# A change to a kernel

A Trainium2 kernel in Tile. Each change is traced through the code before it is run; then its result is given, and at the end why.

## The inputs

From the reference program:

~~~python
kernel_name = 'mk_flamingo_gated_d1_seqx_r2_4d1db9'
~~~

The reference program's inputs, by name, type and shape:

~~~text
x: float32 [8, 512, 512]
ctx_1024: float32 [8, 512, 512]
g_xattn: float32 [1]
g_ffn: float32 [1]
L0_xattn_Wq: float32 [512, 512]
L0_xattn_bq: float32 [512]
L0_xattn_Wk: float32 [512, 512]
L0_xattn_bk: float32 [512]
L0_xattn_Wv: float32 [512, 512]
L0_xattn_bv: float32 [512]
L0_xattn_Wo: float32 [512, 512]
L0_xattn_bo: float32 [512]
L0_ffn_Wr: float32 [512, 8]
L0_ffn_br: float32 [8]
L0_ffn_W1: float32 [8, 512, 2048]
L0_ffn_b1: float32 [8, 2048]
L0_ffn_W2: float32 [8, 2048, 512]
L0_ffn_b2: float32 [8, 512]
~~~

## The kernel

This version passes the check below.

~~~python
from contextlib import ExitStack
import concourse.bass as bass
import concourse.tile as tile
from concourse import mybir
from concourse.masks import make_identity, make_upper_triangular
from concourse._compat import with_exitstack
F32 = mybir.dt.float32
I32 = mybir.dt.int32
AF = mybir.ActivationFunctionType
ALU = mybir.AluOpType
AX = mybir.AxisListType
PSUM = bass.MemoryType.PSUM
DRAM = bass.MemoryType.DRAM
P = 128
B, S, D = 8, 512, 512
NH, HD = 16, 32
DC = D // P
TT = S // P
NT = B * TT
E, HID = 8, 2048
HC = HID // P
CAP = 615
CAPP = 624
HALF = CAPP // 2
ROWS = [P, P, P, P, CAPP - 4 * P]
NST = len(ROWS)
EPS = 1e-5
SCALE = 1.0 / float(HD) ** 0.5
TOP_BIT = 29
@with_exitstack
def gated_block(ctx: ExitStack, tc: tile.TileContext, a: dict, out: bass.AP):
    nc = tc.nc
    const = ctx.enter_context(tc.tile_pool(name="const", bufs=1))
    keep = ctx.enter_context(tc.tile_pool(name="keep", bufs=1))
    dram = ctx.enter_context(tc.tile_pool(name="dram", bufs=1, space=DRAM))
    ident = const.tile([P, P], F32, name="ident")
    make_identity(nc, ident)
    nhalf = const.tile([P, TT], F32, name="nhalf")
    nc.gpsimd.memset(nhalf, -0.5)
    def rows_of(ap, n, name):
        t = const.tile([P, n], F32, name=name)
        nc.sync.dma_start(out=t, in_=ap.partition_broadcast(P))
        return t
    xb = [keep.tile([P, TT, D], F32, name=f"xb{b}") for b in range(B)]
    logits = keep.tile([P, E, NT], F32, name="logits")
    xn_rows = dram.tile([B * S, D], F32, name="xn_rows")
    eo_rows = dram.tile([E * CAPP, D], F32, name="eo_rows")
    def load_x(b):
        nc.sync.dma_start(out=xb[b], in_=a["x"][b].rearrange("(j p) d -> p j d", p=P))
    load_x(0)
    tg_x = rows_of(a["g_xattn"], 1, "tg_x")
    nc.scalar.activation(tg_x, tg_x, AF.Tanh)
    tg_f = rows_of(a["g_ffn"], 1, "tg_f")
    nc.scalar.activation(tg_f, tg_f, AF.Tanh)
    br_b = rows_of(a["br"], E, "br_b")
    wr = const.tile([P, DC, E], F32, name="wr")
    nc.sync.dma_start(out=wr, in_=a["Wr"].rearrange("(c p) e -> p c e", p=P))
    def layer_norm(pool, src, dst_of):
        mv = pool.tile([P, TT, 2], F32, name="mv")
        for j in range(TT):
            st = pool.tile([P, 6], F32, name="bnst")
            nc.vector.bn_stats(st, src[:, j, :])
            nc.vector.bn_aggr(mv[:, j, :], st)
        rstd = pool.tile([P, TT], F32, name="rstd")
        nc.vector.tensor_scalar(rstd, mv[:, :, 1], EPS, None, ALU.add)
        nc.gpsimd.tensor_tensor(rstd, rstd, nhalf, ALU.pow)
        for j in range(TT):
            dst = dst_of(j)
            nc.vector.tensor_scalar(
                dst, src[:, j, :], mv[:, j, 0:1], rstd[:, j : j + 1], ALU.subtract, ALU.mult
            )
            yield j, dst
    with ExitStack() as at:
        wts = at.enter_context(tc.tile_pool(name="wts", bufs=1))
        acts = at.enter_context(tc.tile_pool(name="acts", bufs=1))
        probs = at.enter_context(tc.tile_pool(name="probs", bufs=2))
        small = at.enter_context(tc.tile_pool(name="small", bufs=4))
        ps_s = at.enter_context(tc.tile_pool(name="ps_s", bufs=2, space=PSUM))
        ps_t = at.enter_context(tc.tile_pool(name="ps_t", bufs=2, space=PSUM))
        ps_o = at.enter_context(tc.tile_pool(name="ps_o", bufs=2, space=PSUM))
        ctx_t, xn_t, q_t, k_t, v_s, o_t = {}, {}, {}, {}, {}, {}
        def load_ctx(b):
            ctx_t[b] = acts.tile([P, DC, S], F32, tag="ctx_t", name=f"ctx_t{b}")
            nc.sync.dma_start(out=ctx_t[b], in_=a["ctx_t"][b].rearrange("(c p) s -> p c s", p=P))
        w = {}
        def load_w(n):
            w[n] = wts.tile([P, DC, D], F32, name=f"w{n}")
            nc.sync.dma_start(out=w[n], in_=a[f"W{n}_t"].rearrange("(c p) o -> p c o", p=P))
        load_w("q")
        load_ctx(0)
        load_w("k")
        bq = wts.tile([P, DC], F32, name="bq")
        nc.sync.dma_start(out=bq, in_=a["bq_t"])
        bk = wts.tile([P, DC], F32, name="bk")
        nc.sync.dma_start(out=bk, in_=a["bk_t"])
        load_w("v")
        bv_b = wts.tile([P, D], F32, name="bv_b")
        nc.sync.dma_start(out=bv_b, in_=a["bv"].partition_broadcast(P))
        load_w("o")
        bo_b = wts.tile([P, D], F32, name="bo_b")
        nc.sync.dma_start(out=bo_b, in_=a["bo"].partition_broadcast(P))
        nc.vector.tensor_scalar(bo_b, bo_b, tg_x, None, ALU.mult)
        def transposed(src, dst):
            pt = ps_t.tile([P, DC, P], F32, tag="pt", name="pt")
            for c in range(DC):
                nc.tensor.transpose(pt[:, c, :], src[:, c * P : (c + 1) * P], ident)
            return pt, dst
        def ln1(b):
            xn_t[b] = acts.tile([P, DC, S], F32, tag="xn_t", name=f"xn_t{b}")
            def row(j):
                return probs.tile([P, D], F32, tag="xn", name="xn")
            for j, xn in layer_norm(small, xb[b], row):
                pt, dst = transposed(xn, xn_t[b][:, :, j * P : (j + 1) * P])
                nc.vector.tensor_copy(dst, pt)
        def qk(b):
            q_t[b] = acts.tile([P, DC, S], F32, tag="q_t", name=f"q_t{b}")
            k_t[b] = acts.tile([P, DC, S], F32, tag="k_t", name=f"k_t{b}")
            for c2 in range(DC // 2):
                for wt, src, dst, bias in ((w["q"], xn_t[b], q_t[b], bq), (w["k"], ctx_t[b], k_t[b], bk)):
                    ps = ps_s.tile([P, 2, S], F32, tag="ps", name="ps_qk")
                    for i in range(2):
                        c = 2 * c2 + i
                        for ic in range(DC):
                            nc.tensor.matmul(
                                ps[:, i, :],
                                lhsT=wt[:, ic, c * P : (c + 1) * P],
                                rhs=src[:, ic, :],
                                start=(ic == 0),
                                stop=(ic == DC - 1),
                            )
                        if i == 0:
                            nc.scalar.activation(dst[:, c, :], ps[:, i, :], AF.Identity, bias=bias[:, c : c + 1])
                        else:
                            nc.vector.tensor_scalar(dst[:, c, :], ps[:, i, :], bias[:, c : c + 1], None, ALU.add)
        def vv(b):
            v_s[b] = acts.tile([P, TT, D], F32, tag="v_s", name=f"v_s{b}")
            for j2 in range(TT // 2):
                ps = ps_s.tile([P, 2, S], F32, tag="ps", name="ps_v")
                for i in range(2):
                    j = 2 * j2 + i
                    for ic in range(DC):
                        nc.tensor.matmul(
                            ps[:, i, :],
                            lhsT=ctx_t[b][:, ic, j * P : (j + 1) * P],
                            rhs=w["v"][:, ic, :],
                            start=(ic == 0),
                            stop=(ic == DC - 1),
                        )
                    nc.vector.tensor_tensor(v_s[b][:, j, :], ps[:, i, :], bv_b, ALU.add)
        p_sb, p_t, po = {}, {}, {}
        def scores(u):
            b, hp, qc = u
            c, off = hp // 2, (hp % 2) * 64
            ps = ps_s.tile([P, 2, S], F32, tag="ps", name="ps_s")
            for i in range(2):
                r = slice(off + i * HD, off + (i + 1) * HD)
                nc.tensor.matmul(
                    ps[:, i, :],
                    lhsT=q_t[b][r, c, qc * P : (qc + 1) * P],
                    rhs=k_t[b][r, c, :],
                    start=True,
                    stop=True,
                )
            nm = small.tile([P, 2], F32, name="nm")
            nc.vector.tensor_reduce(nm, ps, AX.X, ALU.max)
            nc.vector.tensor_scalar(nm, nm, -SCALE, None, ALU.mult)
            pr = probs.tile([P, 2, S], F32, tag="pr", name="pr")
            rs = small.tile([P, 2], F32, name="rs")
            for i in range(2):
                nc.scalar.activation(
                    pr[:, i, :], ps[:, i, :], AF.Exp, bias=nm[:, i : i + 1], scale=SCALE, accum_out=rs[:, i : i + 1]
                )
            nc.vector.reciprocal(rs, rs)
            for i in range(2):
                nc.vector.tensor_scalar(pr[:, i, :], pr[:, i, :], rs[:, i : i + 1], None, ALU.mult)
            p_sb[u] = pr
        def transposes(u):
            b, hp, qc = u
            if qc == 0:
                p_t[b, hp] = [probs.tile([P, TT, S], F32, tag=f"p_t{i}", name=f"p_t{i}", bufs=1) for i in range(2)]
            pr = p_sb.pop(u)
            for i in range(2):
                pt, dst = transposed(pr[:, i, :], p_t[b, hp][i][:, :, qc * P : (qc + 1) * P])
                if i == 0:
                    nc.vector.tensor_copy(dst, pt)
                else:
                    nc.scalar.copy(dst, pt)
        def weighted(b, hp):
            c, off = hp // 2, (hp % 2) * 64
            if hp == 0:
                o_t[b] = acts.tile([P, DC, S], F32, tag="o_t", name=f"o_t{b}")
            if hp % 2 == 0:
                po[b] = ps_o.tile([P, S], F32, tag="po", name="po")
            pts = p_t.pop((b, hp))
            for i in range(2):
                h = 2 * hp + i
                for kc in range(TT):
                    nc.tensor.matmul(
                        po[b][off + i * HD : off + (i + 1) * HD, :],
                        lhsT=v_s[b][:, kc, h * HD : (h + 1) * HD],
                        rhs=pts[i][:, kc, :],
                        start=(kc == 0),
                        stop=(kc == TT - 1),
                    )
            if hp % 2 == 1:
                nc.vector.tensor_copy(o_t[b][:, c, :], po[b])
        def finish(b):
            for j2 in range(TT // 2):
                ps = ps_s.tile([P, 2, S], F32, tag="ps", name="ps_y")
                for i in range(2):
                    j = 2 * j2 + i
                    nc.gpsimd.tensor_tensor(xb[b][:, j, :], xb[b][:, j, :], bo_b, ALU.add)
                    for ic in range(DC):
                        nc.tensor.matmul(
                            ps[:, i, :],
                            lhsT=o_t[b][:, ic, j * P : (j + 1) * P],
                            rhs=w["o"][:, ic, :],
                            start=(ic == 0),
                            stop=(ic == DC - 1),
                        )
                    nc.vector.scalar_tensor_tensor(
                        xb[b][:, j, :], ps[:, i, :], tg_x, xb[b][:, j, :], ALU.mult, ALU.add
                    )
            def row(j):
                return probs.tile([P, D], F32, tag="xn", name="xn2")
            for j, xn in layer_norm(small, xb[b], row):
                t = b * TT + j
                nc.sync.dma_start(out=xn_rows[t * P : (t + 1) * P, :], in_=xn)
                xt = probs.tile([P, DC, P], F32, tag="xn2_t", name="xn2_t")
                pt, dst = transposed(xn, xt)
                nc.scalar.copy(dst, pt)
                pl = ps_t.tile([P, E], F32, tag="pt", name="pl")
                for c in range(DC):
                    nc.tensor.matmul(pl, lhsT=xt[:, c, :], rhs=wr[:, c, :], start=(c == 0), stop=(c == DC - 1))
                nc.vector.tensor_tensor(logits[:, :, t], pl, br_b, ALU.add)
        units = [(b, hp, qc) for b in range(B) for hp in range(NH // 2) for qc in range(TT)]
        ln1(0)
        qk(0)
        scores(units[0])
        vv(0)
        for n, u in enumerate(units):
            b, hp, qc = u
            if n + 1 < len(units):
                nxt = units[n + 1]
                if nxt[0] != b:
                    qk(b + 1)
                scores(nxt)
            if qc == 0 and n:
                prev = units[n - 1]
                weighted(prev[0], prev[1])
                if prev[0] != b:
                    vv(b)
                    finish(b - 1)
            transposes(u)
            if b + 1 < B and hp == 2 and qc == 0:
                load_x(b + 1)
                load_ctx(b + 1)
            if b + 1 < B and hp == 5 and qc == 0:
                ln1(b + 1)
        weighted(B - 1, NH // 2 - 1)
        finish(B - 1)
    rt = ctx.enter_context(tc.tile_pool(name="rt", bufs=1))
    wp = ctx.enter_context(tc.tile_pool(name="wp", bufs=3))
    hot = ctx.enter_context(tc.tile_pool(name="hot", bufs=2))
    ex = ctx.enter_context(tc.tile_pool(name="ex", bufs=2))
    ps_h = ctx.enter_context(tc.tile_pool(name="ps_h", bufs=3, space=PSUM))
    ps_a = ctx.enter_context(tc.tile_pool(name="ps_a", bufs=1, space=PSUM))
    full = [P, E, NT]
    def over_e(t):
        return t.unsqueeze(1).to_broadcast(full)
    def over_t(t):
        return t.unsqueeze(2).to_broadcast(full)
    def by_token(t):
        return t.rearrange("p e t -> p t e")
    def flat(t):
        return t.rearrange("p e t -> p (e t)")
    def rtile(name, shape=None, dt=F32):
        return rt.tile(full if shape is None else shape, dt, name=name)
    tt, stt, ts = nc.vector.tensor_tensor, nc.vector.scalar_tensor_tensor, nc.vector.tensor_scalar
    ones = rtile("ones", [P, P])
    nc.gpsimd.memset(ones, 1.0)
    before = rtile("before", [P, P])
    make_upper_triangular(nc, before, val=1.0, diag=False)
    e_m8 = rtile("e_m8")
    nc.gpsimd.iota(
        e_m8, [[1, E], [0, NT]], base=-E, channel_multiplier=0, allow_small_or_imprecise_dtypes=True
    )
    e_row = rtile("e_row")
    nc.gpsimd.iota(
        e_row, [[CAPP, E], [0, NT]], base=0, channel_multiplier=0, allow_small_or_imprecise_dtypes=True
    )
    tok = rtile("tok", [P, NT])
    nc.gpsimd.iota(tok, [[P, NT]], base=0, channel_multiplier=1, allow_small_or_imprecise_dtypes=True)
    lane = rtile("lane", [P, P])
    nc.gpsimd.iota(lane, [[1, P]], base=0, channel_multiplier=0, allow_small_or_imprecise_dtypes=True)
    tile_no = rtile("tile_no", [P, NST])
    nc.gpsimd.iota(tile_no, [[1, NST]], base=1, channel_multiplier=0, allow_small_or_imprecise_dtypes=True)
    carry = rtile("carry")
    nc.gpsimd.memset(carry, 1.0)
    nc.gpsimd.memset(carry[:, :, 0:1], 0.0)
    bits = rtile("bits", [P, TOP_BIT + 1], I32)
    for i in range(TOP_BIT + 1):
        nc.gpsimd.memset(bits[:, i : i + 1], 1 << i)
    b1 = rtile("b1", [P, E * HC])
    nc.sync.dma_start(out=b1, in_=a["b1_t"])
    mx = rtile("mx", [P, NT])
    nc.vector.tensor_reduce(mx, by_token(logits), AX.X, ALU.max)
    pr = rtile("pr_r")
    tt(pr, logits, over_e(mx), ALU.subtract)
    nc.scalar.activation(pr, pr, AF.Exp)
    sm = rtile("sm", [P, NT])
    nc.vector.tensor_reduce(sm, by_token(pr), AX.X, ALU.add)
    nc.vector.reciprocal(sm, sm)
    tt(pr, pr, over_e(sm), ALU.mult)
    def largest(p, k):
        m = rtile(f"m{k}", [P, NT])
        nc.vector.tensor_reduce(m, by_token(p), AX.X, ALU.max)
        oh = rtile(f"oh{k}")
        tt(oh, p, over_e(m), ALU.is_equal)
        stt(flat(oh), flat(oh), -float(E), flat(e_m8), ALU.mult, ALU.add)
        first = rtile(f"first{k}", [P, NT])
        nc.vector.tensor_reduce(first, by_token(oh), AX.X, ALU.min)
        ts(first, first, float(E), None, ALU.add)
        tt(oh, e_m8, over_e(first), ALU.is_equal)
        return m, oh
    m0, oh0 = largest(pr, 0)
    rest = rtile("rest")
    stt(flat(rest), flat(oh0), -2.0, flat(pr), ALU.mult, ALU.add)
    m1, oh1 = largest(rest, 1)
    gate = rtile("gate")
    chosen = rtile("chosen")
    tt(chosen, oh0, oh1, ALU.add)
    tt(gate, pr, chosen, ALU.mult)
    stt(flat(gate), flat(chosen), -1.0, flat(gate), ALU.add, ALU.add)
    hits = rtile("hits")
    def total(mask, name):
        part = rt.tile([P, E], F32, tag="part", name="part")
        nc.vector.tensor_reduce(part, mask, AX.X, ALU.add)
        ps = ps_h.tile([P, E], F32, tag="ph", name=name)
        nc.tensor.matmul(ps, lhsT=ones, rhs=part, start=True, stop=True)
        return ps
    thr = rtile("thr", [P, E], I32)
    nc.vector.memset(thr, 0)
    cand = rtile("cand", [P, E], I32)
    inc = rtile("inc", [P, E], I32)
    for i in range(TOP_BIT, -1, -1):
        tt(cand, thr, bits[:, i : i + 1].to_broadcast([P, E]), ALU.bitwise_or)
        tt(hits, gate, over_t(cand.bitcast(F32)), ALU.is_ge)
        cnt = total(hits, "cnt")
        ts(inc, cnt, float(CAP), float(1 << i), ALU.is_ge, ALU.mult)
        tt(thr, thr, inc, ALU.bitwise_or)
    def places(mask, dst):
        ps = ps_h.tile([P, 2, E * NT], F32, tag="ph", name="places")
        nc.tensor.matmul(ps[:, 0, :], lhsT=before, rhs=flat(mask), start=True, stop=True)
        nc.tensor.matmul(ps[:, 1, :], lhsT=ones, rhs=flat(mask), start=True, stop=True)
        tot = rt.tile([P, E * NT], F32, tag="tot", name="tot")
        nc.vector.tensor_copy(tot, ps[:, 1, :])
        run = rt.tile([P, E * NT], F32, tag="run", name="run")
        nc.vector.tensor_tensor_scan(run, flat(carry), tot, 0.0, ALU.mult, ALU.add)
        tt(run, run, tot, ALU.subtract)
        tt(flat(dst), ps[:, 0, :], run, ALU.add)
    sel = rtile("sel")
    ties = rtile("ties")
    pos = rtile("pos")
    need = rtile("need", [P, E])
    tt(sel, gate, over_t(thr.bitcast(F32)), ALU.is_gt)
    tt(ties, gate, over_t(thr.bitcast(F32)), ALU.is_equal)
    above = total(sel, "above")
    ts(need, above, -1.0, float(CAP), ALU.mult, ALU.add)
    places(ties, pos)
    tt(hits, pos, over_t(need), ALU.is_lt)
    tt(ties, ties, hits, ALU.mult)
    tt(sel, sel, ties, ALU.add)
    places(sel, pos)
    pos_i = rtile("pos_i", dt=I32)
    nc.vector.tensor_copy(pos_i, pos)
    lo_i = rtile("lo_i", dt=I32)
    ts(lo_i, pos_i, P - 1, None, ALU.bitwise_and)
    ts(pos_i, pos_i, 7, None, ALU.logical_shift_right)
    lo = rtile("lo")
    nc.vector.tensor_copy(lo, lo_i)
    hi = rtile("hi")
    nc.vector.tensor_copy(hi, pos_i)
    stt(flat(hi), flat(hi), 1.0, flat(sel), ALU.add, ALU.mult)
    slots = rtile("slots", [P, E, NST], I32)
    def slot_tokens(e):
        by_tile = hot.tile([P, NT, NST], F32, tag="by_tile", name="by_tile")
        tt(
            by_tile,
            hi[:, e, :].unsqueeze(2).to_broadcast([P, NT, NST]),
            tile_no.unsqueeze(1).to_broadcast([P, NT, NST]),
            ALU.is_equal,
        )
        tt(by_tile, by_tile, tok.unsqueeze(2).to_broadcast([P, NT, NST]), ALU.mult)
        ps = ps_h.tile([P, NST], F32, tag="ph", name="slot_ps")
        step = NT // 4
        for g in range(4):
            by_lane = hot.tile([P, step, P], F32, tag="by_lane", name="by_lane")
            tt(
                by_lane,
                lo[:, e, g * step : (g + 1) * step].unsqueeze(2).to_broadcast([P, step, P]),
                lane.unsqueeze(1).to_broadcast([P, step, P]),
                ALU.is_equal,
            )
            for j in range(step):
                t = g * step + j
                nc.tensor.matmul(
                    ps, lhsT=by_lane[:, j, :], rhs=by_tile[:, t, :], start=(t == 0), stop=(t == NT - 1)
                )
        nc.vector.tensor_copy(slots[:, e, :], ps)
    xg, xg_t = {}, {}
    def gather(e):
        slot_tokens(e)
        xg[e] = []
        for s, m in enumerate(ROWS):
            t = ex.tile([P, D], F32, tag="xg", name="xg", bufs=NST)
            nc.gpsimd.indirect_dma_start(
                out=t[:m, :],
                out_offset=None,
                in_=xn_rows[:, :],
                in_offset=bass.IndirectOffsetOnAxis(ap=slots[:m, e, s : s + 1], axis=0),
            )
            xg[e].append(t)
    def turn(e):
        xg_t[e] = ex.tile([P, DC, CAPP], F32, tag="xg_t", name="xg_t")
        for s, (t, m) in enumerate(zip(xg.pop(e), ROWS)):
            pt = ps_h.tile([P, DC, P], F32, tag="ph", name="pt_x")
            for c in range(DC):
                nc.tensor.transpose(pt[:, c, :m], t[:m, c * P : (c + 1) * P], ident[:m, :m])
            nc.vector.tensor_copy(xg_t[e][:, :, s * P : s * P + m], pt[:, :, :m])
    gather(0)
    pick = rtile("pick")
    rows, gs = [], []
    ts(pick, pos, float(CAP - 1), None, ALU.min)
    tt(pick, pick, e_row, ALU.add)
    for k, (oh, m) in enumerate(((oh0, m0), (oh1, m1))):
        tt(hits, oh, pick, ALU.mult)
        r = rtile(f"row{k}", [P, NT], I32)
        with nc.allow_low_precision(reason="whole numbers"):
            nc.vector.tensor_reduce(r, by_token(hits), AX.X, ALU.add)
        tt(hits, oh, sel, ALU.mult)
        g = rtile(f"gs{k}", [P, NT])
        nc.vector.tensor_reduce(g, by_token(hits), AX.X, ALU.add)
        tt(g, g, m, ALU.mult)
        ts(g, g, tg_f, None, ALU.mult)
        rows.append(r)
        gs.append(g)
    turn(0)
    gather(1)
    HG = 4
    for e in range(E):
        b2 = ex.tile([P, D], F32, tag="b2", name="b2")
        nc.sync.dma_start(out=b2, in_=a["b2"][e].partition_broadcast(P))
        acc = [ps_a.tile([P, D], F32, tag=f"acc{s}", name=f"acc{s}") for s in range(NST)]
        w1 = w2 = None
        pending = None
        def down(hc, h, w2):
            for s, m in enumerate(ROWS):
                nc.tensor.matmul(
                    acc[s][:m, :],
                    lhsT=h[:, s * P : s * P + m],
                    rhs=w2[:, hc % HG, :],
                    start=(hc == 0),
                    stop=(hc == HC - 1),
                )
        for hc in range(HC):
            if hc % HG == 0:
                g0 = hc * P
                w1 = wp.tile([P, DC, HG * P], F32, tag="w1", name="w1")
                nc.sync.dma_start(
                    out=w1, in_=a["W1"][e, :, g0 : g0 + HG * P].rearrange("(c p) h -> p c h", p=P)
                )
                w2 = wp.tile([P, HG, D], F32, tag="w2", name="w2")
                nc.sync.dma_start(
                    out=w2, in_=a["W2"][e, g0 : g0 + HG * P, :].rearrange("(c p) d -> p c d", p=P)
                )
            h = ex.tile([P, CAPP], F32, tag="h", name="h", bufs=3)
            for half in range(2):
                cols = slice(half * HALF, (half + 1) * HALF)
                ph = ps_h.tile([P, HALF], F32, tag="ph", name="ph")
                for c in range(DC):
                    nc.tensor.matmul(
                        ph,
                        lhsT=w1[:, c, (hc % HG) * P : (hc % HG + 1) * P],
                        rhs=xg_t[e][:, c, cols],
                        start=(c == 0),
                        stop=(c == DC - 1),
                    )
                nc.scalar.activation(h[:, cols], ph, AF.Silu, bias=b1[:, e * HC + hc : e * HC + hc + 1])
            if pending is not None:
                down(*pending)
            pending = (hc, h, w2)
            if hc == HC // 2 and e + 1 < E:
                turn(e + 1)
                if e + 2 < E:
                    gather(e + 2)
        down(*pending)
        for s, m in enumerate(ROWS):
            eo = ex.tile([P, D], F32, tag="eo", name="eo", bufs=4)
            tt(eo[:m, :], acc[s][:m, :], b2[:m, :], ALU.add)
            r0 = e * CAPP + s * P
            nc.sync.dma_start(out=eo_rows[r0 : r0 + m, :], in_=eo[:m, :])
    out_r = out.rearrange("b (j p) d -> (b j) p d", p=P)
    for t in range(NT):
        acc_x = xb[t // TT][:, t % TT, :]
        for k in range(2):
            y = ex.tile([P, D], F32, tag="xg", name="y", bufs=NST)
            nc.gpsimd.indirect_dma_start(
                out=y,
                out_offset=None,
                in_=eo_rows[:, :],
                in_offset=bass.IndirectOffsetOnAxis(ap=rows[k][:, t : t + 1], axis=0),
            )
            stt(acc_x, y, gs[k][:, t : t + 1], acc_x, ALU.mult, ALU.add)
        nc.sync.dma_start(out=out_r[t], in_=acc_x)
def kernel(**inputs):
    import numpy as np
    import concourse.bacc as bacc
    from concourse.bass_utils import run_bass_kernel_spmd as run
    g = {k.removeprefix("L0_xattn_").removeprefix("L0_ffn_"): np.asarray(v) for k, v in inputs.items()}
    arrays = {
        "x": g["x"],
        "ctx_t": g["ctx_1024"].transpose(0, 2, 1),
        "g_xattn": g["g_xattn"],
        "g_ffn": g["g_ffn"],
        **{f"W{n}_t": g[f"W{n}"].T for n in "qkvo"},
        "bq_t": g["bq"].reshape(DC, P).T,
        "bk_t": g["bk"].reshape(DC, P).T,
        "bv": g["bv"],
        "bo": g["bo"],
        "Wr": g["Wr"],
        "br": g["br"],
        "W1": g["W1"],
        "b1_t": g["b1"].reshape(E * HC, P).T,
        "W2": g["W2"],
        "b2": g["b2"],
    }
    arrays = {f"in_{k}": np.ascontiguousarray(v) for k, v in arrays.items()}
    nc = bacc.Bacc("TRN2", target_bir_lowering=False, num_devices=1)
    aps = {
        k.removeprefix("in_"): nc.dram_tensor(k, v.shape, mybir.dt.from_np(v.dtype), kind="ExternalInput").ap()
        for k, v in arrays.items()
    }
    out = nc.dram_tensor("out_x", (B, S, D), F32, kind="ExternalOutput").ap()
    with tile.TileContext(nc) as tc:
        gated_block(tc, aps, out)
    r = run(nc, [arrays], core_ids=[0])
    return r.results[0]["out_x"]
~~~

## The check

Each version is built for the chip and then run in the instruction-level simulator with its race detector on. The run must end, and the outputs must be finite and agree with the reference within bounds. A version can fail by a data race, a semaphore race, a deadlock, NaN or inf, wrong values, a read of memory that it has not written, or a refusal by the build. The simulator fills memory that was never written with NaN and refuses most reads of bytes that still belong to an earlier tile. Tile gives a tile its slot at its first write; tiles of one tag take their slots in the order in which the code first writes them, while other ready work may be reordered; a deadlock over slots is found when the kernel is built.

## Change 1, to the kernel above

~~~diff
--- before.py
+++ after.py
@@ -14,6 +14,7 @@
 P = 128
 B, S, D = 8, 512, 512
 NH, HD = 16, 32
+QH = P // HD
 DC = D // P
 TT = S // P
 NT = B * TT
@@ -35,230 +36,305 @@
     dram = ctx.enter_context(tc.tile_pool(name="dram", bufs=1, space=DRAM))
     ident = const.tile([P, P], F32, name="ident")
     make_identity(nc, ident)
-    nhalf = const.tile([P, TT], F32, name="nhalf")
+    nhalf = const.tile([P, 1], F32, name="nhalf")
     nc.gpsimd.memset(nhalf, -0.5)
     def rows_of(ap, n, name):
         t = const.tile([P, n], F32, name=name)
         nc.sync.dma_start(out=t, in_=ap.partition_broadcast(P))
         return t
-    xb = [keep.tile([P, TT, D], F32, name=f"xb{b}") for b in range(B)]
     logits = keep.tile([P, E, NT], F32, name="logits")
     xn_rows = dram.tile([B * S, D], F32, name="xn_rows")
+    x1_rows = dram.tile([B * S, D], F32, name="x1_rows")
     eo_rows = dram.tile([E * CAPP, D], F32, name="eo_rows")
-    def load_x(b):
-        nc.sync.dma_start(out=xb[b], in_=a["x"][b].rearrange("(j p) d -> p j d", p=P))
-    load_x(0)
     tg_x = rows_of(a["g_xattn"], 1, "tg_x")
     nc.scalar.activation(tg_x, tg_x, AF.Tanh)
     tg_f = rows_of(a["g_ffn"], 1, "tg_f")
     nc.scalar.activation(tg_f, tg_f, AF.Tanh)
-    br_b = rows_of(a["br"], E, "br_b")
+    br_c = const.tile([E, 1], F32, name="br_c")
+    nc.sync.dma_start(out=br_c, in_=a["br"].rearrange("(e o) -> e o", o=1))
     wr = const.tile([P, DC, E], F32, name="wr")
     nc.sync.dma_start(out=wr, in_=a["Wr"].rearrange("(c p) e -> p c e", p=P))
-    def layer_norm(pool, src, dst_of):
-        mv = pool.tile([P, TT, 2], F32, name="mv")
-        for j in range(TT):
-            st = pool.tile([P, 6], F32, name="bnst")
-            nc.vector.bn_stats(st, src[:, j, :])
-            nc.vector.bn_aggr(mv[:, j, :], st)
-        rstd = pool.tile([P, TT], F32, name="rstd")
-        nc.vector.tensor_scalar(rstd, mv[:, :, 1], EPS, None, ALU.add)
-        nc.gpsimd.tensor_tensor(rstd, rstd, nhalf, ALU.pow)
-        for j in range(TT):
-            dst = dst_of(j)
-            nc.vector.tensor_scalar(
-                dst, src[:, j, :], mv[:, j, 0:1], rstd[:, j : j + 1], ALU.subtract, ALU.mult
-            )
-            yield j, dst
     with ExitStack() as at:
         wts = at.enter_context(tc.tile_pool(name="wts", bufs=1))
-        acts = at.enter_context(tc.tile_pool(name="acts", bufs=1))
+        acts = at.enter_context(tc.tile_pool(name="acts", bufs=2))
         probs = at.enter_context(tc.tile_pool(name="probs", bufs=2))
         small = at.enter_context(tc.tile_pool(name="small", bufs=4))
         ps_s = at.enter_context(tc.tile_pool(name="ps_s", bufs=2, space=PSUM))
         ps_t = at.enter_context(tc.tile_pool(name="ps_t", bufs=2, space=PSUM))
-        ps_o = at.enter_context(tc.tile_pool(name="ps_o", bufs=2, space=PSUM))
-        ctx_t, xn_t, q_t, k_t, v_s, o_t = {}, {}, {}, {}, {}, {}
-        def load_ctx(b):
-            ctx_t[b] = acts.tile([P, DC, S], F32, tag="ctx_t", name=f"ctx_t{b}")
-            nc.sync.dma_start(out=ctx_t[b], in_=a["ctx_t"][b].rearrange("(c p) s -> p c s", p=P))
+        ps_p = at.enter_context(tc.tile_pool(name="ps_p", bufs=1, space=PSUM))
+        ps_o = at.enter_context(tc.tile_pool(name="ps_o", bufs=1, space=PSUM))
+        x_in, ctx_t, xn_t, q_t, k_t, v_s, o_t = {}, {}, {}, {}, {}, {}, {}
         w = {}
         def load_w(n):
             w[n] = wts.tile([P, DC, D], F32, name=f"w{n}")
             nc.sync.dma_start(out=w[n], in_=a[f"W{n}_t"].rearrange("(c p) o -> p c o", p=P))
-        load_w("q")
-        load_ctx(0)
-        load_w("k")
-        bq = wts.tile([P, DC], F32, name="bq")
-        nc.sync.dma_start(out=bq, in_=a["bq_t"])
-        bk = wts.tile([P, DC], F32, name="bk")
-        nc.sync.dma_start(out=bk, in_=a["bk_t"])
-        load_w("v")
-        bv_b = wts.tile([P, D], F32, name="bv_b")
-        nc.sync.dma_start(out=bv_b, in_=a["bv"].partition_broadcast(P))
-        load_w("o")
-        bo_b = wts.tile([P, D], F32, name="bo_b")
-        nc.sync.dma_start(out=bo_b, in_=a["bo"].partition_broadcast(P))
-        nc.vector.tensor_scalar(bo_b, bo_b, tg_x, None, ALU.mult)
-        def transposed(src, dst):
+        def load_ctx(b):
+            ctx_t[b] = acts.tile([P, DC, S], F32, tag="ctx_t", name=f"ctx_t{b}")
+            nc.sync.dma_start(out=ctx_t[b], in_=a["ctx_t"][b].rearrange("(c p) s -> p c s", p=P))
+        def load_x(b, j, use):
+            t = acts.tile([P, D], F32, tag=f"x_{use}", name=f"x_{use}", bufs=4)
+            nc.sync.dma_start(out=t, in_=a["x"][b, j * P : (j + 1) * P, :])
+            x_in[use, b, j] = t
+        def load_bias(n):
+            t = wts.tile([P, DC], F32, name=f"b{n}")
+            nc.sync.dma_start(out=t, in_=a[f"b{n}_t"])
+            return t
+        stat = {}
+        def norm_stats(key, src):
+            mv = small.tile([P, 2], F32, name="mv")
+            st = small.tile([P, 6], F32, name="bnst")
+            nc.vector.bn_stats(st, src)
+            nc.vector.bn_aggr(mv, st)
+            rstd = small.tile([P, 1], F32, name="rstd")
+            nc.vector.tensor_scalar(rstd, mv[:, 1:2], EPS, None, ALU.add)
+            nc.gpsimd.tensor_tensor(rstd, rstd, nhalf, ALU.pow)
+            stat[key] = (src, mv, rstd)
+        def norm_apply(key):
+            src, mv, rstd = stat.pop(key)
+            xn = probs.tile([P, D], F32, tag="xn", name="xn", bufs=3)
+            nc.vector.tensor_scalar(xn, src, mv[:, 0:1], rstd, ALU.subtract, ALU.mult)
+            return xn
+        def turned(src):
             pt = ps_t.tile([P, DC, P], F32, tag="pt", name="pt")
             for c in range(DC):
                 nc.tensor.transpose(pt[:, c, :], src[:, c * P : (c + 1) * P], ident)
-            return pt, dst
-        def ln1(b):
-            xn_t[b] = acts.tile([P, DC, S], F32, tag="xn_t", name=f"xn_t{b}")
-            def row(j):
-                return probs.tile([P, D], F32, tag="xn", name="xn")
-            for j, xn in layer_norm(small, xb[b], row):
-                pt, dst = transposed(xn, xn_t[b][:, :, j * P : (j + 1) * P])
-                nc.vector.tensor_copy(dst, pt)
-        def qk(b):
-            q_t[b] = acts.tile([P, DC, S], F32, tag="q_t", name=f"q_t{b}")
-            k_t[b] = acts.tile([P, DC, S], F32, tag="k_t", name=f"k_t{b}")
-            for c2 in range(DC // 2):
-                for wt, src, dst, bias in ((w["q"], xn_t[b], q_t[b], bq), (w["k"], ctx_t[b], k_t[b], bk)):
-                    ps = ps_s.tile([P, 2, S], F32, tag="ps", name="ps_qk")
-                    for i in range(2):
-                        c = 2 * c2 + i
-                        for ic in range(DC):
-                            nc.tensor.matmul(
-                                ps[:, i, :],
-                                lhsT=wt[:, ic, c * P : (c + 1) * P],
-                                rhs=src[:, ic, :],
-                                start=(ic == 0),
-                                stop=(ic == DC - 1),
-                            )
-                        if i == 0:
-                            nc.scalar.activation(dst[:, c, :], ps[:, i, :], AF.Identity, bias=bias[:, c : c + 1])
-                        else:
-                            nc.vector.tensor_scalar(dst[:, c, :], ps[:, i, :], bias[:, c : c + 1], None, ALU.add)
-        def vv(b):
-            v_s[b] = acts.tile([P, TT, D], F32, tag="v_s", name=f"v_s{b}")
-            for j2 in range(TT // 2):
-                ps = ps_s.tile([P, 2, S], F32, tag="ps", name="ps_v")
-                for i in range(2):
-                    j = 2 * j2 + i
-                    for ic in range(DC):
-                        nc.tensor.matmul(
-                            ps[:, i, :],
-                            lhsT=ctx_t[b][:, ic, j * P : (j + 1) * P],
-                            rhs=w["v"][:, ic, :],
-                            start=(ic == 0),
-                            stop=(ic == DC - 1),
-                        )
-                    nc.vector.tensor_tensor(v_s[b][:, j, :], ps[:, i, :], bv_b, ALU.add)
-        p_sb, p_t, po = {}, {}, {}
+            return pt
+        rows_n = {}
+        def ln1_stats(b, j):
+            norm_stats((1, b, j), x_in.pop((1, b, j)))
+        def ln1_apply(b, j):
+            rows_n[1, b, j] = norm_apply((1, b, j))
+        def ln1_turn(b, j):
+            if j == 0:
+                xn_t[b] = acts.tile([P, DC, S], F32, tag="xn_t", name=f"xn_t{b}")
+            pt = turned(rows_n.pop((1, b, j)))
+            nc.scalar.copy(xn_t[b][:, :, j * P : (j + 1) * P], pt)
+        def ln2_stats(b, j):
+            norm_stats((2, b, j), x_in[2, b, j])
+        def ln2_apply(b, j):
+            t = b * TT + j
+            xn = norm_apply((2, b, j))
+            nc.sync.dma_start(out=x1_rows[t * P : (t + 1) * P, :], in_=x_in.pop((2, b, j)))
+            nc.sync.dma_start(out=xn_rows[t * P : (t + 1) * P, :], in_=xn)
+            rows_n[2, b, j] = xn
+        def ln2_turn(b, j):
+            xt = probs.tile([P, DC, P], F32, tag="xn2_t", name="xn2_t")
+            pt = turned(rows_n.pop((2, b, j)))
+            nc.scalar.copy(xt, pt)
+            rows_n[3, b, j] = xt
+        def route(b, j):
+            t = b * TT + j
+            xt = rows_n.pop((3, b, j))
+            pl = ps_t.tile([P, P], F32, tag="pt", name="pl")
+            for c in range(DC):
+                nc.tensor.matmul(pl[:E, :], lhsT=wr[:, c, :], rhs=xt[:, c, :], start=(c == 0), stop=(c == DC - 1))
+            lt = small.tile([E, P], F32, name="lt")
+            nc.scalar.activation(lt, pl[:E, :], AF.Identity, bias=br_c)
+            rows_n[4, b, j] = lt
+        def route_turn(b, j):
+            pl = ps_t.tile([P, E], F32, tag="pt", name="pl_t")
+            nc.tensor.transpose(pl, rows_n.pop((4, b, j)), ident[:E, :E])
+            nc.vector.tensor_copy(logits[:, :, b * TT + j], pl)
+        def group(lhs, rhs):
+            ps = ps_p.tile([P, S], F32, tag="pj", name="pj")
+            for ic in range(DC):
+                nc.tensor.matmul(ps, lhsT=lhs(ic), rhs=rhs(ic), start=(ic == 0), stop=(ic == DC - 1))
+            return ps
+        def cols(i):
+            return slice(i * P, (i + 1) * P)
+        def proj_q(b, c):
+            ps = group(lambda ic: w["q"][:, ic, cols(c)], lambda ic: xn_t[b][:, ic, :])
+            q_t[b, c] = acts.tile([P, S], F32, tag="q_t", name="q_t")
+            nc.scalar.activation(q_t[b, c], ps, AF.Identity, bias=bq[:, c : c + 1], scale=SCALE)
+        def proj_k(b, c):
+            ps = group(lambda ic: w["k"][:, ic, cols(c)], lambda ic: ctx_t[b][:, ic, :])
+            k_t[b, c] = acts.tile([P, S], F32, tag="k_t", name="k_t")
+            nc.scalar.activation(k_t[b, c], ps, AF.Identity, bias=bk[:, c : c + 1])
+        def proj_v(b, j):
+            if j == 0:
+                v_s[b] = acts.tile([P, TT, D], F32, tag="v_s", name=f"v_s{b}")
+            ps = group(lambda ic: ctx_t[b][:, ic, cols(j)], lambda ic: w["v"][:, ic, :])
+            nc.vector.tensor_tensor(v_s[b][:, j, :], ps, bv_b, ALU.add)
+        def proj_o(b, j):
+            x = x_in[2, b, j]
+            nc.gpsimd.tensor_tensor(x, x, bo_b, ALU.add)
+            ps = group(lambda ic: o_t[b][:, ic, cols(j)], lambda ic: w["o"][:, ic, :])
+            nc.vector.scalar_tensor_tensor(x, ps, tg_x, x, ALU.mult, ALU.add)
+        p_sb, p_t, sums, recips = {}, {}, {}, {}
         def scores(u):
-            b, hp, qc = u
-            c, off = hp // 2, (hp % 2) * 64
-            ps = ps_s.tile([P, 2, S], F32, tag="ps", name="ps_s")
-            for i in range(2):
-                r = slice(off + i * HD, off + (i + 1) * HD)
+            b, c, qc = u
+            if qc == 0:
+                sums[b, c] = small.tile([P, TT, QH], F32, name="sums", bufs=2)
+            ps = [ps_s.tile([P, 2, S], F32, tag="s", name="s") for _ in range(2)]
+            for i in range(QH):
+                r = slice(i * HD, (i + 1) * HD)
                 nc.tensor.matmul(
-                    ps[:, i, :],
-                    lhsT=q_t[b][r, c, qc * P : (qc + 1) * P],
-                    rhs=k_t[b][r, c, :],
+                    ps[i // 2][:, i % 2, :],
+                    lhsT=q_t[b, c][r, cols(qc)],
+                    rhs=k_t[b, c][r, :],
                     start=True,
                     stop=True,
                 )
-            nm = small.tile([P, 2], F32, name="nm")
-            nc.vector.tensor_reduce(nm, ps, AX.X, ALU.max)
-            nc.vector.tensor_scalar(nm, nm, -SCALE, None, ALU.mult)
-            pr = probs.tile([P, 2, S], F32, tag="pr", name="pr")
-            rs = small.tile([P, 2], F32, name="rs")
+            nm = small.tile([P, QH], F32, name="nm")
             for i in range(2):
+                nc.vector.tensor_reduce(nm[:, 2 * i : 2 * i + 2], ps[i], AX.X, ALU.max, negate=True)
+            return ps, nm
+        def soften(u, ps, nm):
+            b, c, qc = u
+            pr = probs.tile([P, QH, S], F32, tag="pr", name="pr")
+            for i in range(QH):
                 nc.scalar.activation(
-                    pr[:, i, :], ps[:, i, :], AF.Exp, bias=nm[:, i : i + 1], scale=SCALE, accum_out=rs[:, i : i + 1]
+                    pr[:, i, :],
+                    ps[i // 2][:, i % 2, :],
+                    AF.Exp,
+                    bias=nm[:, i : i + 1],
+                    accum_out=sums[b, c][:, qc, i : i + 1],
                 )
-            nc.vector.reciprocal(rs, rs)
-            for i in range(2):
-                nc.vector.tensor_scalar(pr[:, i, :], pr[:, i, :], rs[:, i : i + 1], None, ALU.mult)
             p_sb[u] = pr
-        def transposes(u):
-            b, hp, qc = u
-            if qc == 0:
-                p_t[b, hp] = [probs.tile([P, TT, S], F32, tag=f"p_t{i}", name=f"p_t{i}", bufs=1) for i in range(2)]
-            pr = p_sb.pop(u)
-            for i in range(2):
-                pt, dst = transposed(pr[:, i, :], p_t[b, hp][i][:, :, qc * P : (qc + 1) * P])
-                if i == 0:
-                    nc.vector.tensor_copy(dst, pt)
-                else:
-                    nc.scalar.copy(dst, pt)
-        def weighted(b, hp):
-            c, off = hp // 2, (hp % 2) * 64
-            if hp == 0:
+        def turn_heads(u, heads, evict):
+            b, c, qc = u
+            if qc == 0 and heads[0] == 0:
+                p_t[b, c] = [
+                    probs.tile([P, TT, S], F32, tag=f"p_t{i}", name=f"p_t{i}", bufs=1) for i in range(QH)
+                ]
+            for i in heads:
+                pt = turned(p_sb[u][:, i, :])
+                evict(p_t[b, c][i][:, :, cols(qc)], pt)
+        def weighted(b, c):
+            if c == 0:
                 o_t[b] = acts.tile([P, DC, S], F32, tag="o_t", name=f"o_t{b}")
-            if hp % 2 == 0:
-                po[b] = ps_o.tile([P, S], F32, tag="po", name="po")
-            pts = p_t.pop((b, hp))
-            for i in range(2):
-                h = 2 * hp + i
-                for kc in range(TT):
+            rc = small.tile([P, TT, QH], F32, name="rc", bufs=2)
+            nc.vector.reciprocal(rc, sums.pop((b, c)))
+            wide = small.tile([P, TT, QH, HD], F32, name="wide", bufs=1)
+            nc.gpsimd.tensor_copy(wide, rc.unsqueeze(3).to_broadcast([P, TT, QH, HD]))
+            po = ps_o.tile([P, S], F32, tag="po", name="po")
+            pts = p_t.pop((b, c))
+            for kc in range(TT):
+                for i in range(QH):
+                    h = QH * c + i
                     nc.tensor.matmul(
-                        po[b][off + i * HD : off + (i + 1) * HD, :],
+                        po[i * HD : (i + 1) * HD, :],
                         lhsT=v_s[b][:, kc, h * HD : (h + 1) * HD],
                         rhs=pts[i][:, kc, :],
                         start=(kc == 0),
                         stop=(kc == TT - 1),
                     )
-            if hp % 2 == 1:
-                nc.vector.tensor_copy(o_t[b][:, c, :], po[b])
-        def finish(b):
-            for j2 in range(TT // 2):
-                ps = ps_s.tile([P, 2, S], F32, tag="ps", name="ps_y")
-                for i in range(2):
-                    j = 2 * j2 + i
-                    nc.gpsimd.tensor_tensor(xb[b][:, j, :], xb[b][:, j, :], bo_b, ALU.add)
-                    for ic in range(DC):
-                        nc.tensor.matmul(
-                            ps[:, i, :],
-                            lhsT=o_t[b][:, ic, j * P : (j + 1) * P],
-                            rhs=w["o"][:, ic, :],
-                            start=(ic == 0),
-                            stop=(ic == DC - 1),
-                        )
-                    nc.vector.scalar_tensor_tensor(
-                        xb[b][:, j, :], ps[:, i, :], tg_x, xb[b][:, j, :], ALU.mult, ALU.add
-                    )
-            def row(j):
-                return probs.tile([P, D], F32, tag="xn", name="xn2")
-            for j, xn in layer_norm(small, xb[b], row):
-                t = b * TT + j
-                nc.sync.dma_start(out=xn_rows[t * P : (t + 1) * P, :], in_=xn)
-                xt = probs.tile([P, DC, P], F32, tag="xn2_t", name="xn2_t")
-                pt, dst = transposed(xn, xt)
-                nc.scalar.copy(dst, pt)
-                pl = ps_t.tile([P, E], F32, tag="pt", name="pl")
-                for c in range(DC):
-                    nc.tensor.matmul(pl, lhsT=xt[:, c, :], rhs=wr[:, c, :], start=(c == 0), stop=(c == DC - 1))
-                nc.vector.tensor_tensor(logits[:, :, t], pl, br_b, ALU.add)
-        units = [(b, hp, qc) for b in range(B) for hp in range(NH // 2) for qc in range(TT)]
-        ln1(0)
-        qk(0)
-        scores(units[0])
-        vv(0)
-        for n, u in enumerate(units):
-            b, hp, qc = u
-            if n + 1 < len(units):
-                nxt = units[n + 1]
-                if nxt[0] != b:
-                    qk(b + 1)
-                scores(nxt)
-            if qc == 0 and n:
-                prev = units[n - 1]
-                weighted(prev[0], prev[1])
-                if prev[0] != b:
-                    vv(b)
-                    finish(b - 1)
-            transposes(u)
-            if b + 1 < B and hp == 2 and qc == 0:
-                load_x(b + 1)
-                load_ctx(b + 1)
-            if b + 1 < B and hp == 5 and qc == 0:
-                ln1(b + 1)
-        weighted(B - 1, NH // 2 - 1)
-        finish(B - 1)
+            pt = ps_t.tile([P, TT, P], F32, tag="pt", name="pt_r")
+            for qc in range(TT):
+                nc.tensor.transpose(pt[:, qc, :], wide[:, qc, :, :].rearrange("p h d -> p (h d)"), ident)
+            over = probs.tile([P, S], F32, tag="over", name="over", bufs=1)
+            nc.scalar.copy(over, pt.rearrange("p c q -> p (c q)"))
+            nc.vector.tensor_tensor(o_t[b][:, c, :], po, over, ALU.mult)
+        def on_act(dst, src):
+            nc.scalar.copy(dst, src)
+        def on_dve(dst, src):
+            nc.vector.tensor_copy(dst, src)
+        def tasks(b, c, qc):
+            nb, nc_ = (b, c + 1) if c + 1 < DC else (b + 1, 0)
+            main, more = [], []
+            if qc == 0 and nb < B:
+                main.append((proj_q, nb, nc_))
+            if qc == 1 and nb < B:
+                main.append((proj_k, nb, nc_))
+            if qc == 2 and b + 1 < B:
+                main.append((proj_v, b + 1, c))
+            if qc == 3 and b > 0:
+                main.append((proj_o, b - 1, c))
+            if b + 1 < B:
+                for j in {0: (0,), 1: (1,), 2: (2, 3), 3: ()}[c]:
+                    step = (ln1_stats, ln1_apply, ln1_turn)
+                    if qc < 3:
+                        more.append((step[qc], b + 1, j))
+            pb, pc = (b, c - 1) if c else (b - 1, DC - 1)
+            if pb > 0:
+                more.append(((ln2_stats, ln2_apply, ln2_turn, route)[qc], pb - 1, pc))
+            ppb, ppc = (pb, pc - 1) if pc else (pb - 1, DC - 1)
+            if ppb > 0 and qc == 0:
+                more.append((route_turn, ppb - 1, ppc))
+            return main, more
+        def loads(b, c, qc):
+            if qc == 2 and c == 2 and b + 2 < B:
+                load_ctx(b + 2)
+            if qc == 0:
+                if b + 1 < B and c == 0:
+                    for j in range(2, TT):
+                        load_x(b + 1, j, 1)
+                if b + 2 < B and c == 3:
+                    for j in range(2):
+                        load_x(b + 2, j, 1)
+                if b > 0:
+                    load_x(b - 1, c, 2)
+        with tc.manual_schedule():
+            for j in range(TT):
+                load_x(0, j, 1)
+            load_w("q")
+            load_ctx(0)
+            load_w("k")
+            bq = load_bias("q")
+            nc.vector.tensor_scalar(bq, bq, SCALE, None, ALU.mult)
+            bk = load_bias("k")
+            load_w("v")
+            bv_b = wts.tile([P, D], F32, name="bv_b")
+            nc.sync.dma_start(out=bv_b, in_=a["bv"].partition_broadcast(P))
+            load_ctx(1)
+            for j in range(2):
+                load_x(1, j, 1)
+            load_w("o")
+            bo_b = wts.tile([P, D], F32, name="bo_b")
+            nc.sync.dma_start(out=bo_b, in_=a["bo"].partition_broadcast(P))
+            nc.vector.tensor_scalar(bo_b, bo_b, tg_x, None, ALU.mult)
+            for j in range(TT):
+                ln1_stats(0, j)
+                ln1_apply(0, j)
+                ln1_turn(0, j)
+            proj_q(0, 0)
+            proj_k(0, 0)
+            units = [(b, c, qc) for b in range(B) for c in range(DC) for qc in range(TT)]
+            soften(units[0], *scores(units[0]))
+            for j in range(TT):
+                proj_v(0, j)
+            for n, u in enumerate(units):
+                b, c, qc = u
+                loads(b, c, qc)
+                main, more = tasks(b, c, qc)
+                nxt = units[n + 1] if n + 1 < len(units) else None
+                if nxt:
+                    ps, nm = scores(nxt)
+                if qc:
+                    turn_heads(u, (0, 1), on_act)
+                if nxt:
+                    soften(nxt, ps, nm)
+                for f, *args in main:
+                    f(*args)
+                if qc == 0:
+                    if n:
+                        weighted(*units[n - 1][:2])
+                    turn_heads(u, (0, 1), on_act)
+                for f, *args in more:
+                    f(*args)
+                turn_heads(u, (2, 3), on_dve)
+                p_sb.pop(u)
+            weighted(B - 1, DC - 1)
+            ln2_stats(B - 2, DC - 1)
+            ln2_apply(B - 2, DC - 1)
+            ln2_turn(B - 2, DC - 1)
+            route_turn(B - 2, DC - 2)
+            route(B - 2, DC - 1)
+            for j in range(TT):
+                load_x(B - 1, j, 2)
+            for j in range(TT + 2):
+                if j < TT:
+                    proj_o(B - 1, j)
+                    ln2_stats(B - 1, j)
+                if 1 <= j <= TT:
+                    ln2_apply(B - 1, j - 1)
+                    ln2_turn(B - 1, j - 1)
+                if j == 1:
+                    route_turn(B - 2, DC - 1)
+                if j > 1:
+                    route(B - 1, j - 2)
+            for j in range(TT):
+                route_turn(B - 1, j)
     rt = ctx.enter_context(tc.tile_pool(name="rt", bufs=1))
     wp = ctx.enter_context(tc.tile_pool(name="wp", bufs=3))
     hot = ctx.enter_context(tc.tile_pool(name="hot", bufs=2))
@@ -502,7 +578,8 @@
             nc.sync.dma_start(out=eo_rows[r0 : r0 + m, :], in_=eo[:m, :])
     out_r = out.rearrange("b (j p) d -> (b j) p d", p=P)
     for t in range(NT):
-        acc_x = xb[t // TT][:, t % TT, :]
+        acc_x = ex.tile([P, D], F32, tag="x1", name="x1", bufs=4)
+        nc.sync.dma_start(out=acc_x, in_=x1_rows[t * P : (t + 1) * P, :])
         for k in range(2):
             y = ex.tile([P, D], F32, tag="xg", name="y", bufs=NST)
             nc.gpsimd.indirect_dma_start(
~~~

### Trace

1. Hunks in order.
- Constants: `QH = 4`; `nhalf` becomes [P,1]. The resident `xb` is removed and DRAM `x1_rows` added. `br_b` becomes the column `br_c` [E,1].
- Pools: `acts` has two buffers; PSUM pools are `ps_s` (2 x 2 banks), `ps_t` (2), `ps_p` (1) and `ps_o` (1).
- Loads: `load_x` writes one [P,D] tile with tag `x_1` or `x_2`, each `bufs=4`.
- Norms and routing: split into stats, apply, turn, `route` and `route_turn`, using tags `xn` (3), `xn2_t` (2), `lt`, `mv` and `rstd` (4).
- Projections: one-bank groups, with q and k tiles per head group.
- Attention: four heads per unit. Division by the sum moves to `weighted`, through `rc`, `wide` and `over`.
- Schedule: everything in the attention part is issued inside `tc.manual_schedule()`.
- Tail: `acc_x` is loaded from `x1_rows` into tag `x1` (4).

2. PSUM space. 4 + 2 + 1 + 1 = 8 banks, exactly the eight in a partition. `scores` writes i = 0..3 into four different banks: tile i//2, bank i%2. Its four K=32 row tiles therefore never share a bank. In `weighted`, each head writes its own 32-partition quadrant of `po`. The Trainium skill's PSUM page makes the zero region bank x written quadrants, so interleaving four heads over `kc` does not clear another head's bits. These are column tiles with K=128, not different row tiles. This closes.

3. SBUF space during attention, per partition. `wts` is about 36 KiB. `acts` is ctx 16, x_1 8, x_2 8, xn_t 16, q 4, k 4, v 16, o 16 = 88. `probs` is xn 6, xn2_t 4, pr 16, p_t 32, over 2 = 60. `small` is about 3, and constants with logits about 2. The total near 189 KiB is clear of 208.

4. Softmax numerics. `proj_q` scales by SCALE, and `bq` is multiplied by SCALE beforehand, so q is SCALE*(xW+b). `nm` is the negated row maximum through `negate=True`, so the exponential is exp(s-max). `sums[b, c][:, qc, i]` receives each sum. `wide[q,qc,h,d]` copies the reciprocal; its transpose puts row h*32+d against column qc*128+q, the same layout as `po`. The product is correct. The VectorE multiply reads `po` from PSUM and `over` from SBUF, so only one input is in PSUM. The GpSimd copy touches only SBUF.

5. Routing. `pl[:E,:]` is logits transposed, [8,128], with the bias per partition. `route_turn` transposes [8,128] with `ident[:E, :E]` into [128,8]. Layout closes.

6. Steady-state lifetimes.
- At (b,0,2), `xn_t[b+1]` takes the slot of b-1. Its last part is turned at (b,2,2), and `proj_q(b+1,0)` comes at (b,3,0).
- `load_ctx(b+2)` at (b,2,2) follows `proj_k(b,3)` at (b,2,1), the last reader of `ctx_t[b]`.
- `v_s[b+1]` starts at (b,0,2), after `weighted(b-1,3)` at (b,0,0).
- The `q_t` of group c is last read by scores issued at (b,c,2), before its slot is refilled at (b,c+1,0).
- `p_t` has one slot: at qc 0, `weighted(*units[n - 1][:2])` precedes the first `turn_heads`.
- At c=2, qc=1, two ln1 rows and one ln2 row are live in `xn`, matching three buffers.
These close.

7. ln2 timing. For b=1,c=0, `load_x(0,0,2)` occurs at qc 0 and `proj_o(0,0)` at qc 3. The next group has (pb,pc)=(1,0), so `ln2_stats(0,0)` follows. At the end, the last loop group routes (6,2); the tail does (6,3) and turns (6,2). Four final `lt` tiles for b=7 fit four buffers, since `route_turn(6,3)` runs at j=1 before `route(7,0)` at j=2. Every tile's logits are written once.

8. Name reuse. `cols` is a function during attention and is rebound to a slice in the expert loop, after the last attention call. `nc_` does not shadow `nc`. No fault.

9. Prologue slots of tag `x_1`. The first lines under the manual schedule are `for j in range(TT): load_x(0, j, 1)`: four tiles, filling all of `bufs=4`. After the weights and context comes `for j in range(2): load_x(1, j, 1)`. These are tiles five and six. Which instruction frees slot 0? The readers of tile (0,0) are `nc.vector.bn_stats(st, src)` in `ln1_stats(0,0)` and the subtraction in `ln1_apply(0,0)`. Both are written later, after `bo_b`.

10. Could the sync queue merely wait there while VectorE advances? In code order the sync queue is: four x loads, Wq, ctx0, Wk, bq, bk, Wv, bv, ctx1, x(1,0), x(1,1), Wo, bo_b. The VectorE queue is: `bq` multiply, `nc.vector.tensor_scalar(bo_b, bo_b, tg_x, None, ALU.mult)`, then `bn_stats` for (0,0). x(1,0) waits for `ln1_apply(0,0)`; that sits behind the `bo_b` multiply; that waits for the `bo_b` DMA; that sits behind x(1,0) on sync. The cycle closes over two in-order streams, so it does not depend on timing. A strictly sequential slot allocator stops even earlier, at the fifth `x_1` tile with no release before it.

11. Is there an escape? It exists only if `manual_schedule` still lets ready work pass a blocked instruction. Then `load_w("o")` and `bo_b` overtake x(1,0), the multiply runs and slot 0 is freed. The body of `manual_schedule` is not printed. The name, and the hand interleaving of every step, point to code order being kept.

12. The same tag later: at (0,0,0), x(1,2) and x(1,3) join x(1,0) and x(1,1), exactly four. At (b,3,0), x(b+2,0..1) reuse tiles already applied by (b,2,1). The excess is confined to the prologue. `load_ctx(1)` is the second `ctx_t` tile and fits two buffers.

13. Final reload. `x1_rows` is written in `ln2_apply` for all 32 token tiles before the `acc_x` loads read it, and Tile tracks that DRAM tile. `acc_x` is private per t with four buffers. This closes.

14. Weighing. Arithmetic, PSUM and steady-state slots hold. The one fault is the prologue's fifth `x_1` tile, whose slot is freed only by VectorE work queued behind the `bo_b` multiply. With code order kept, the forecast is a deadlock, most likely found at build. The doubt rests on how literally the manual schedule keeps the order.

Verdict before the run: it deadlocks (chance of passing: 32 in 100).

### Result

The version deadlocked.

~~~text
DeadlockException: Deadlock detected!
Tile x_1_135 (needed by I-136, InstDMACopy from kernel.py::76) is waiting for a slot of tag 'x_1' (without tag= or offset=, a tile's tag is its name) of pool 'acts' (bufs=4); all of that tag's slots are held by x_1_110, x_1_112, x_1_114, x_1_116.
If the tiles on a line above must be live at the same time, raise bufs= for their tag or give some of them another tag.
  line 622, in kernel: with tile.TileContext(nc) as tc:
~~~

## Trying a fix

Steps 9 and 10 found this fault. The four holders x_1_110 to x_1_116 are the batch 0 loads; x_1_135 at I-136 is the fifth tile, load_x(1, 0, 1). The batch 1 pair must follow the batch 0 norms that free the slots, as steady state already does with bufs=4.

~~~diff
--- before.py
+++ after.py
@@ -278,6 +278,4 @@
             nc.sync.dma_start(out=bv_b, in_=a["bv"].partition_broadcast(P))
             load_ctx(1)
-            for j in range(2):
-                load_x(1, j, 1)
             load_w("o")
             bo_b = wts.tile([P, D], F32, name="bo_b")
@@ -288,4 +286,6 @@
                 ln1_apply(0, j)
                 ln1_turn(0, j)
+            for j in range(2):
+                load_x(1, j, 1)
             proj_q(0, 0)
             proj_k(0, 0)
~~~

Each ln1_apply(0, j) is now written before the fifth and sixth x_1 tiles, so their slots have releases ahead of them. x(1,2) and x(1,3) then bring the live count to four, within bufs=4, and no memory is added. The other tags, recounted through loop and tail, free each slot before its reuse. The remaining risk is a numerical or race fault that the build error hid. Chance of passing: 86 in 100.

The patched version passed the check.

The pass confirms that the moved pair of loads cures the fault and that no second fault was hidden behind it; the patched version was not run on a chip. `load_ctx(1)` stays early. What is given up is an early place for the pair on the sync queue: the loads now follow the loads of `w["o"]` and `bo_b`. The forecast's counts for `x_1` hold, but its "must follow" is too strict. Six buffers for `x_1` would also give the fifth and sixth tiles their slots, at a cost of 4 KiB per partition, which fits; that version was not run.

## Why change 1 failed

Under `tc.manual_schedule()` code order is kept on each engine, so once all the slots of a tag are taken, its next tile can take one only if the last use of a tile that holds a slot does not itself wait, through the engines' queues, behind the next tile's first write. The rule rests on the build's refusal and the printed order of the code. The kernel before the change gave each batch its own `xb{b}` tile, so no x load waited for a slot.

On a chip. The build stops while the instructions are being ordered, so no program exists and nothing reaches a chip.

The trace in hindsight. Steps 9 and 10 decided it.

One false number stands in step 3, "`small` is about 3". `wide` is 2,048 bytes, four `lt` buffers are 2,048, two each of `sums` and `rc` are 256, and four each of `mv`, `bnst`, `rstd` and `nm` are 208. That is 4,560 bytes before padding, so the total is about 190.5 KiB rather than 189, still clear of 208.

Step 11 rested on a guess about the unprinted `manual_schedule`. The result settles that no later work freed a slot. The pass of the patched version supports the steady-state slot counts of steps 6, 7 and 12.

To carry over. When resident tiles become rotating ones under a hand-kept order, count the first writes of each tag from the prologue on. Check that before first write number `bufs` + 1, and before each later one, the code has already written the last use of the tile whose slot it takes, or that this last use does not wait behind that write through the engines' queues.
